# A change to a kernel

A Trainium2 kernel in Tile for eight cores. Each change is traced through the code before it is run; then its result is given, and at the end why.

## The inputs

From the reference program:

~~~python
kernel_name = 'mk_macaron_d2_jaxref_r8_bb349e'
~~~

The reference program's inputs, by name, type and shape, before any split over the cores:

~~~text
L0_attn_x: bfloat16 [16, 256, 128]
L0_attn_W_theta: bfloat16 [32, 128]
L0_attn_W_phi: bfloat16 [32, 128]
L0_attn_W_g: bfloat16 [128, 128]
L0_ffn_w1_w: bfloat16 [512, 128]
L0_ffn_w1_s: bfloat16 [512]
L0_ffn_w2_w: bfloat16 [512, 128]
L0_ffn_w2_s: bfloat16 [512]
L0_ffn_h1_w: bfloat16 [512, 512]
L0_ffn_h1_s: bfloat16 [512]
L0_ffn_h2_w: bfloat16 [512, 512]
L0_ffn_h2_s: bfloat16 [512]
L0_ffn_w3_w: bfloat16 [128, 512]
L0_ffn_w3_s: bfloat16 [128]
L1_attn_W_Q: bfloat16 [128, 128]
L1_attn_W_K: bfloat16 [128, 128]
L1_attn_W_V: bfloat16 [128, 128]
L1_attn_W_O: bfloat16 [128, 128]
L1_ffn_Wr: bfloat16 [8, 128]
L1_ffn_A: bfloat16 [8, 64, 128]
L1_ffn_Bw: bfloat16 [8, 128, 64]
~~~

## The kernel

This version passes the check below.

~~~python
import numpy as np
import ml_dtypes
from concourse import mybir
BF = mybir.dt.bfloat16
F32 = mybir.dt.float32
I32 = mybir.dt.int32
ACT = mybir.ActivationFunctionType
OP = mybir.AluOpType
AX = mybir.AxisListType
_SHARD = ("core_a", "core_b", "hbm")
SCALE = float(1.0 / np.sqrt(8.0))
SAFE = 75.0 * 75.0 * 8.0
def input_shard_spec():
    return {"L0_attn_x": (_SHARD, None, None)}
def _consts():
    p = np.arange(128)
    ident = np.eye(128)
    rot = np.zeros((128, 128))
    rot[p[1::2], p[0::2]] = -1.0
    rot[p[0::2], p[1::2]] = 1.0
    mneg = np.where(p[None, :] > p[:, None], -1e30, 0.0)
    blk = (p[None, :] // 8 == p[:, None] // 8).astype(np.float32)
    sel = np.repeat(p[:, None, None] % 32 == np.arange(4)[None, :, None], 128, axis=2).reshape(128, 512)
    b = np.concatenate([ident, rot, blk, np.zeros((128, 128)), mneg, sel], axis=1).astype(ml_dtypes.bfloat16)
    onehot = 0.25 * (p[:, None] // 16 == np.arange(8)[None, :])
    half = (p[:, None] // 8 % 4 == np.arange(4)[None, :])
    k = (p % 8) // 2
    inv = 10000.0 ** (-2.0 * k / 8.0)
    ang = np.arange(256)[None, :] * inv[:, None]
    f = np.concatenate([onehot, half, np.cos(ang), np.sin(ang)], axis=1).astype(np.float32)
    return b, f
def kernel(tc, ins, outs):
    nc = tc.nc
    out = outs[0]
    cb_np, cf_np = _consts()
    cb_d = nc.inline_tensor(cb_np, name="cbf")
    cf_d = nc.inline_tensor(cf_np, name="cff")
    with (
        tc.sbuf_pool(name="wp", bufs=1) as wp,
        tc.sbuf_pool(name="ap", bufs=2) as sp,
        tc.psum_pool(name="rp", bufs=1) as rp,
        tc.psum_pool(name="pp", bufs=6) as pp,
    ):
        def psum(dt=F32):
            return pp.tile([128, 512 if dt == F32 else 1024], dt, name="ps", tag="ps")
        x_sb = wp.tile([128, 4, 128], BF, name="x_sb")
        idt = wp.tile([128, 128], BF, name="idt")
        cb = wp.tile([128, 1152], BF, name="cb")
        cf = wp.tile([128, 524], F32, name="cf")
        sc = wp.tile([128, 17], BF, name="sc")
        w1n = wp.tile([128, 4, 128], BF, name="w1n")
        w2n = wp.tile([128, 4, 128], BF, name="w2n")
        h1n = wp.tile([128, 4, 512], BF, name="h1n")
        h2n = wp.tile([128, 4, 512], BF, name="h2n")
        w3n = wp.tile([128, 512], BF, name="w3n")
        wth = wp.tile([128, 128], BF, name="wth")
        wph = wp.tile([128, 128], BF, name="wph")
        wgn = wp.tile([128, 128], BF, name="wgn")
        wqn = wp.tile([128, 4, 128], BF, name="wqn")
        ann = wp.tile([128, 4, 128], BF, name="ann")
        bwn = wp.tile([128, 8, 64], BF, name="bwn")
        wrn = wp.tile([128, 128], BF, name="wrn")
        nmT = [wp.tile([128, 256], BF, name=f"nmT{b}") for b in range(2)]
        vag = [wp.tile([128, 2, 16, 9], BF, name=f"vag{b}") for b in range(2)]
        ident = idt[:]
        rot, blk = cb[:, 128:256], cb[:, 256:384]
        mneg = cb[:, 384:640]
        sel = cb[:, 640:1152].rearrange("p (j s) -> p j s", j=4)
        onehot, m4 = cf[:, 0:8], cf[:, 8:12]
        cossin = cf[:, 12:524]
        neghalf = wp.tile([128, 2], F32, name="neghalf")
        rows4 = lambda a: a[:, :].rearrange("(p t) i -> p t i", t=4)
        scol = lambda n: ins[f"L0_ffn_{n}_s"][:].rearrange("(p t) -> p t", t=4)
        nc.sync.dma_start(out=x_sb[:].rearrange("p (b t) f -> p b t f", b=2),
                          in_=ins["L0_attn_x"][:, :, :].rearrange("b (p t) f -> p b t f", p=128))
        nc.scalar.dma_start(out=sc[:, 0:4], in_=scol("w1"))
        nc.sync.dma_start(out=w1n[:], in_=rows4(ins["L0_ffn_w1_w"]))
        nc.scalar.dma_start(out=sc[:, 4:8], in_=scol("w2"))
        nc.scalar.dma_start(out=w2n[:], in_=rows4(ins["L0_ffn_w2_w"]))
        nc.sync.dma_start(out=h1n[:], in_=rows4(ins["L0_ffn_h1_w"]))
        nc.scalar.dma_start(out=sc[:, 8:12], in_=scol("h1"))
        nc.scalar.dma_start(out=sc[:, 12:16], in_=scol("h2"))
        nc.sync.dma_start(out=h2n[:], in_=rows4(ins["L0_ffn_h2_w"]))
        nc.scalar.dma_start(out=sc[:, 16:17], in_=ins["L0_ffn_w3_s"][:].rearrange("(t p) -> p t", p=128))
        nc.sync.dma_start(out=w3n[:], in_=ins["L0_ffn_w3_w"][:, :])
        one = wp.tile([128, 128], BF, name="one")
        nc.gpsimd.memset(one[:], 1.0)
        nc.gpsimd.affine_select(out=idt[:], in_=one[:], pattern=[[1, 128]], compare_op=OP.is_equal,
                                fill=0.0, base=0, channel_multiplier=-1)
        nc.vector.memset(neghalf[:], -0.5)
        for t in (wth, wph, wrn):
            nc.gpsimd.memset(t[:], 0.0)
        def late_loads():
            nc.gpsimd.dma_start(out=wgn[:], in_=ins["L0_attn_W_g"][:, :])
            nc.gpsimd.dma_start(out=wph[0:32, :], in_=ins["L0_attn_W_phi"][:, :])
            nc.gpsimd.dma_start(out=wth[0:32, :], in_=ins["L0_attn_W_theta"][:, :])
            nc.sync.dma_start(out=cb[:], in_=cb_d[:, :])
            nc.sync.dma_start(out=ann[:], in_=ins["L1_ffn_A"][:, :, :].rearrange("e r h -> (e r) h").rearrange("(p t) h -> p t h", t=4))
            nc.sync.dma_start(out=bwn[:], in_=ins["L1_ffn_Bw"][:, :, :].rearrange("e h r -> h e r"))
            nc.gpsimd.dma_start(out=wrn[0:8, :], in_=ins["L1_ffn_Wr"][:, :])
            for i, n in enumerate("QKVO"):
                nc.sync.dma_start(out=wqn[:, i, :], in_=ins[f"L1_attn_W_{n}"][:, :])
            nc.sync.dma_start(out=cf[:], in_=cf_d[:, :])
            for b in range(2):
                nc.gpsimd.memset(nmT[b][:], 0.0)
                nc.gpsimd.memset(vag[b][:, :, :, 8:9], 1.0)
        resid = [rp.tile([128, 512], F32, name=f"resid{b}") for b in range(2)]
        def load_resid(b):
            for t in range(2):
                nc.tensor.matmul(resid[b][:, 128 * t:128 * t + 128], lhsT=ident, rhs=x_sb[:, 2 * b + t, :],
                                 start=(t == 0), stop=False, skip_group_check=True)
        def accum(b, t, lhsT, rhs):
            nc.tensor.matmul(resid[b][:, 128 * t:128 * t + 128], lhsT=lhsT, rhs=rhs,
                             start=False, stop=False, skip_group_check=True)
        def layernorm(b, src=None, natural=False):
            st = sp.tile([128, 2, 6], F32, name="st")
            mv = sp.tile([128, 2, 2], F32, name="mv")
            rs = sp.tile([128, 2], F32, name="rs")
            ve = sp.tile([128, 2], F32, name="ve")
            xc = sp.tile([128, 2, 128], F32, name="xc")
            xt = sp.tile([128, 2, 128], BF, name="xt")
            xn = sp.tile([128, 256], BF, name="xn", bufs=4)
            if src is None:
                src = [resid[b][:, 128 * t:128 * t + 128] for t in range(2)]
            for t in range(2):
                nc.vector.bn_stats(st[:, t, :], src[t])
            for t in range(2):
                nc.vector.bn_aggr(mv[:, t, :], st[:, t, :])
            nc.vector.tensor_scalar(ve[:], mv[:, :, 1], 1e-5, None, OP.add)
            nc.gpsimd.tensor_tensor(rs[:], ve[:], neghalf[:], OP.pow)
            for t in range(2):
                nc.vector.tensor_scalar(xc[:, t, :], src[t], mv[:, t, 0:1], None, OP.subtract)
            for t in range(2):
                nc.vector.tensor_scalar(xt[:, t, :], xc[:, t, :], rs[:, t:t + 1], None, OP.mult)
            ps = psum(BF)
            for t in range(2):
                nc.tensor.transpose(ps[:, 128 * t:128 * t + 128], xt[:, t, :], ident)
            if natural:
                nc.vector.tensor_copy(xn[:].rearrange("f (p t) -> f t p", t=2), ps[:, 0:256].rearrange("f (t p) -> f t p", t=2))
            else:
                nc.vector.tensor_copy(xn[:], ps[:, 0:256])
            return xn
        dg = wp.tile([128, 17, 128], BF, name="dg")
        wT = wp.tile([128, 8, 128], BF, name="wT")
        h1T = wp.tile([128, 4, 512], BF, name="h1T")
        h2T = wp.tile([128, 4, 512], BF, name="h2T")
        w3T = wp.tile([128, 4, 128], BF, name="w3T")
        wgT = wp.tile([128, 256], BF, name="wgT")
        wtT = wp.tile([128, 128], BF, name="wtT")
        bwT = wp.tile([128, 4, 128], BF, name="bwT")
        woT = wp.tile([128, 2, 128], BF, name="woT")
        wrT = wp.tile([128, 8], BF, name="wrT")
        wqT = wp.tile([128, 4, 128], BF, name="wqT")
        flat = lambda a: a.rearrange("p a b -> p (a b)")
        vcopy = nc.vector.tensor_copy
        scopy = nc.scalar.copy
        def diag(col, n):
            nc.vector.tensor_tensor(dg[:, col:col + n, :], idt[:].rearrange("p (o f) -> p o f", o=1).to_broadcast([128, n, 128]),
                                    sc[:, col:col + n].rearrange("p (n o) -> p n o", o=1).to_broadcast([128, n, 128]), OP.mult)
        def scaled_T(blocks, cols, dst, copy):
            ps = psum()
            for i, (blk_, c) in enumerate(zip(blocks, cols)):
                nc.tensor.matmul(ps[:, 128 * i:128 * i + 128], lhsT=blk_, rhs=dg[:, c, :], start=True, stop=True)
            copy(dst, ps[:, 0:128 * len(blocks)])
        shalf = lambda o, i: nc.scalar.mul(o, i, 0.5)
        def prep_w1():
            diag(0, 4)
            scaled_T([w1n[:, t, :] for t in range(4)], range(4), flat(wT[:, 0:4, :]), vcopy)
        def prep_w2():
            diag(4, 4)
            scaled_T([w2n[:, t, :] for t in range(4)], range(4, 8), flat(wT[:, 4:8, :]), shalf)
        def prep_h(nat, col, dst, copies):
            diag(col, 4)
            for k in range(4):
                scaled_T([nat[:, t, k::4] for t in range(4)], range(col, col + 4), dst[:, k, :], copies[k])
        def prep_w3():
            diag(16, 1)
            scaled_T([w3n[:, t::4] for t in range(4)], [16] * 4, flat(w3T[:]), shalf)
        def prep_a1():
            ps = psum(BF)
            for t, w in enumerate((wph, wgn, wth)):
                nc.tensor.transpose(ps[:, 128 * t:128 * t + 128], w[:], ident)
            nc.scalar.copy(wgT[:], ps[:, 0:256])
            nc.scalar.copy(wtT[:], ps[:, 256:384])
        def prep_l1():
            ps = psum(BF)
            bf = bwn[:].rearrange("p e r -> p (e r)")
            for t in range(4):
                nc.tensor.transpose(ps[:, 128 * t:128 * t + 128], bf[:, t::4], ident)
            for t, w in enumerate((wqn[:, 2, :], wqn[:, 3, :], wrn[:])):
                nc.tensor.transpose(ps[:, 512 + 128 * t:640 + 128 * t], w, ident)
            nc.scalar.copy(flat(bwT[:]), ps[:, 0:512])
            nc.scalar.copy(flat(woT[:]), ps[:, 512:768])
            nc.scalar.copy(wrT[:], ps[:, 768:776])
            pq = psum()
            for i in range(2):
                nc.tensor.matmul(pq[:, 256 * i:256 * i + 128], lhsT=wqn[:, i, :], rhs=ident, start=True, stop=True)
                nc.tensor.matmul(pq[:, 256 * i + 128:256 * i + 256], lhsT=wqn[:, i, :], rhs=rot, start=True, stop=True)
            nc.scalar.copy(flat(wqT[:]), pq[:])
        def ffn(xn, b):
            g = sp.tile([128, 4, 256], BF, name="g")
            for hf in range(2):
                pa, pb = psum(), psum()
                for i in range(2):
                    nc.tensor.matmul(pa[:, 256 * i:256 * i + 256], lhsT=wT[:, 2 * hf + i, :], rhs=xn[:], start=True, stop=True)
                for i in range(2):
                    nc.tensor.matmul(pb[:, 256 * i:256 * i + 256], lhsT=wT[:, 4 + 2 * hf + i, :], rhs=xn[:], start=True, stop=True)
                th = sp.tile([128, 512], F32, name="th", bufs=4)
                nc.scalar.activation(th[:], pa[:], ACT.Tanh, scale=0.5)
                nc.vector.scalar_tensor_tensor(th[:], th[:], 1.0, pa[:], OP.add, OP.mult)
                nc.vector.tensor_tensor(flat(g[:, 2 * hf:2 * hf + 2, :]), th[:], pb[:], OP.mult)
            def layer(src, wt, name):
                dst = sp.tile([128, 4, 256], BF, name=name)
                ps = [psum(), psum()]
                for kp in range(2):
                    for hf in range(2):
                        for kt in (2 * kp, 2 * kp + 1):
                            for i in range(2):
                                m = 2 * hf + i
                                nc.tensor.matmul(ps[hf][:, 256 * i:256 * i + 256], lhsT=wt[:, kt, 128 * m:128 * m + 128],
                                                 rhs=src[:, kt, :], start=(kt == 0 and i == 0), stop=(kt == 3), skip_group_check=True)
                        if kp == 1:
                            nc.scalar.activation(flat(dst[:, 2 * hf:2 * hf + 2, :]), ps[hf][:], ACT.Gelu)
                return dst
            a1 = layer(g, h1T, "a1")
            a2 = layer(a1, h2T, "a2")
            for kp in range(2):
                for t in range(2):
                    for kt in (2 * kp, 2 * kp + 1):
                        accum(b, t, a2[:, kt, 128 * t:128 * t + 128], w3T[:, kt, :])
        def attn1(xn, b):
            ps = psum()
            for t in range(2):
                nc.tensor.matmul(ps[:, 256 * t:256 * t + 256], lhsT=xn[:, 128 * t:128 * t + 128], rhs=wgT[:], start=True, stop=True)
            pg = sp.tile([128, 2, 256], BF, name="pg")
            nc.vector.tensor_copy(pg[:, 0, :], ps[:, 0:256])
            nc.scalar.copy(pg[:, 1, :], ps[:, 256:512])
            ps2 = psum()
            nc.tensor.matmul(ps2[:, 0:256], lhsT=wtT[:], rhs=xn[:], start=True, stop=True)
            tht = sp.tile([128, 256], BF, name="tht")
            nc.scalar.copy(tht[:], ps2[:, 0:256])
            ps3 = psum()
            for t in range(2):
                nc.tensor.matmul(ps3[:, 0:128], lhsT=pg[:, t, 0:128], rhs=pg[:, t, 128:256], start=(t == 0), stop=(t == 1))
            mm = sp.tile([128, 128], BF, name="mm")
            nc.vector.tensor_scalar(mm[:], ps3[:, 0:128], float(1.0 / np.sqrt(128.0)), None, OP.mult)
            for t in range(2):
                accum(b, t, tht[:, 128 * t:128 * t + 128], mm[:])
        def moe(xn, b):
            ps = psum()
            lg = ps[:, 0:8]
            nc.tensor.matmul(lg, lhsT=xn[:, 0:1].to_broadcast([128, 128]), rhs=wrT[:], start=True, stop=True)
            mx = sp.tile([128, 8], F32, name="mx")
            nc.vector.max(mx[:], lg)
            nm = sp.tile([128, 1], F32, name="nm")
            nc.vector.tensor_scalar(nm[:], mx[:, 0:1], mx[:, 1:2], -0.5, OP.add, OP.mult)
            tg = sp.tile([128, 8], F32, name="tg")
            nc.scalar.activation(tg[:], lg, ACT.Tanh, bias=nm[:])
            gm = sp.tile([128, 8], F32, name="gm")
            nc.vector.scalar_tensor_tensor(gm[:], lg, mx[:, 1:2], onehot, OP.is_ge, OP.mult)
            gs = sp.tile([128, 8], F32, name="gs")
            gate = sp.tile([128, 1], F32, name="gate")
            nc.vector.scalar_tensor_tensor(gs[:], tg[:], 1.0, gm[:], OP.add, OP.mult, accum_out=gate[:])
            bg = sp.tile([128, 4, 128], BF, name="bg")
            nc.vector.tensor_scalar(flat(bg[:]), flat(bwT[:]), gate[:], None, OP.mult)
            ps = psum()
            for t in range(4):
                nc.tensor.matmul(ps[:, 0:128], lhsT=ann[:, t, :], rhs=bg[:, t, :], start=(t == 0), stop=(t == 3))
            wm = sp.tile([128, 128], BF, name="wm")
            nc.vector.scalar_tensor_tensor(wm[:], ident, 0.5, ps[:, 0:128], OP.mult, OP.add)
            for t in range(2):
                accum(b, t, xn[:, 128 * t:128 * t + 128], wm[:])
        qk = [wp.tile([128, 2, 256], BF, name=f"qk{b}") for b in range(2)]
        km = [wp.tile([128, 4, 256], BF, name=f"km{b}") for b in range(2)]
        def qkv(xn, b):
            sq = sp.tile([128, 2, 256], BF, name="sqk")
            for i in range(2):
                ps = psum()
                for r in range(2):
                    nc.tensor.matmul(ps[:, 256 * r:256 * r + 256], lhsT=wqT[:, 2 * i + r, :], rhs=xn[:], start=True, stop=True)
                nc.scalar.square(sq[:, i, :], ps[:, 0:256])
                tmp = sp.tile([128, 512], F32, name="ropet")
                nc.vector.tensor_tensor(tmp[:], ps[:], cossin, OP.mult)
                nc.vector.tensor_tensor(qk[b][:, i, :], tmp[:, 0:256], tmp[:, 256:512], OP.add)
            pn = psum()
            nc.tensor.matmul(pn[:], lhsT=blk, rhs=flat(sq[:]), start=True, stop=True)
            nrm = sp.tile([128, 2], F32, name="nrm")
            nc.vector.tensor_reduce(nrm[:], pn[:].rearrange("p (i s) -> p i s", i=2), AX.X, OP.max)
            prb = sp.tile([128, 1], BF, name="prb")
            nc.vector.tensor_tensor(prb[:], nrm[:, 0:1], nrm[:, 1:2], OP.mult)
            pt = psum(BF)
            nc.tensor.transpose(pt[0:1, 0:128], prb[:], ident)
            bound = sp.tile([1, 1], F32, name="bound")
            nc.vector.tensor_reduce(bound[:], pt[0:1, 0:128], AX.X, OP.max)
            safe = sp.tile([1, 1], I32, name="safe")
            nc.vector.tensor_scalar(safe[:], bound[:], SAFE, None, OP.is_le)
            for j in range(4):
                nc.vector.tensor_scalar(km[b][:, j, :], qk[b][:, 1, :], m4[:, j:j + 1], None, OP.mult)
            pv = psum()
            for t in range(2):
                nc.tensor.matmul(pv[:, 128 * t:128 * t + 128], lhsT=xn[:, 128 * t:128 * t + 128], rhs=woT[:, 0, :], start=True, stop=True)
            nc.scalar.copy(vag[b][:, :, :, 0:8], pv[:, 0:256].rearrange("p (t h d) -> p t h d", t=2, d=8))
            rv = nc.values_load(safe[:], min_val=0, max_val=1)
            with tc.If(rv == 0):
                true_max(b)
        def true_max(b):
            mx = sp.tile([128, 2, 128], BF, name="mx1")
            nc.vector.memset(mx[:], 0.0)
            for g in range(4):
                r = slice(32 * g, 32 * g + 32)
                for j0, nj, qt in ((0, 4, 0), (0, 2, 1), (2, 2, 1)):
                    nk = 128 * (qt + 1)
                    ps = psum()
                    nc.tensor.matmul(ps[:], lhsT=ident, rhs=mneg[:, 256 - nk:256].rearrange("p (o s) -> p o s", o=1).to_broadcast([128, nj, nk]),
                                     start=True, stop=False, skip_group_check=True)
                    nc.tensor.matmul(ps[:], lhsT=qk[b][r, 0, 128 * qt:128 * qt + 128], rhs=km[b][r, j0:j0 + nj, 0:nk],
                                     start=False, stop=True, skip_group_check=True)
                    nc.vector.tensor_reduce(mx[:, qt, 32 * g + j0:32 * g + j0 + nj], ps[:].rearrange("p (j k) -> p j k", j=nj), AX.X, OP.max)
            pt = psum(BF)
            for t in range(2):
                nc.tensor.transpose(pt[:, 128 * t:128 * t + 128], mx[:, t, :], ident)
            nc.vector.tensor_scalar(nmT[b][:], pt[:, 0:256], -1.0, None, OP.mult)
        blocks = ((0, 0), (1, 1), (0, 1))
        on = [wp.tile([128, 2, 16, 8], BF, name=f"on{b}") for b in range(2)]
        def softmax_v(b):
            po = psum()
            first = True
            for kt, qt in blocks:
                pt = sp.tile([128, 16, 128], BF, name=f"p{kt}{qt}")
                banks = [psum() for _ in range(4)]
                for j in range(4):
                    for g in range(4):
                        r = slice(32 * g, 32 * g + 32)
                        o = banks[g][:, 128 * j:128 * j + 128]
                        nc.tensor.matmul(o, lhsT=sel[r, j, :], rhs=nmT[b][r, 128 * qt:128 * qt + 128], start=True, stop=False)
                    for g in range(4):
                        r = slice(32 * g, 32 * g + 32)
                        o = banks[g][:, 128 * j:128 * j + 128]
                        nc.tensor.matmul(o, lhsT=km[b][r, j, 128 * kt:128 * kt + 128],
                                         rhs=qk[b][r, 0, 128 * qt:128 * qt + 128], start=False, stop=True)
                for g in range(4):
                    dst = pt[:, 4 * g:4 * g + 4, :]
                    nc.scalar.activation(dst, banks[g][:].rearrange("p (j k) -> p j k", j=4), ACT.Exp, scale=SCALE)
                    if kt == qt:
                        nc.gpsimd.affine_select(out=dst, in_=dst, pattern=[[0, 4], [1, 128]], compare_op=OP.is_ge,
                                                fill=0.0, base=0, channel_multiplier=-1)
                for h in range(16):
                    nc.tensor.matmul(po[:, 256 * qt + 9 * h:256 * qt + 9 * h + 9], lhsT=pt[:, h, :], rhs=vag[b][:, kt, h, :],
                                     start=first, stop=False, skip_group_check=True)
                    first = False
            po4 = po[:].rearrange("p (t s) -> p t s", t=2)[:, :, 0:144].rearrange("p t (h d) -> p t h d", d=9)
            rec = sp.tile([128, 2, 16, 1], F32, name="rec")
            for t in range(2):
                nc.vector.reciprocal(rec[:, t], po4[:, t, :, 8:9])
                nc.vector.tensor_tensor(on[b][:, t], po4[:, t, :, 0:8], rec[:, t].to_broadcast([128, 16, 8]), OP.mult)
        def wo(b):
            pt2 = psum(BF)
            for t in range(2):
                nc.tensor.transpose(pt2[:, 128 * t:128 * t + 128], on[b][:, t].rearrange("p h d -> p (h d)"), ident)
            oT = sp.tile([128, 256], BF, name="oT")
            nc.vector.tensor_copy(oT[:], pt2[:, 0:256])
            for t in range(2):
                accum(b, t, oT[:, t::2], woT[:, 1, :])
        mine = wp.tile([128, 2, 256], BF, name="mine")
        every = wp.tile([128, 2, 8, 256], BF, name="every")
        def finish_batch(b):
            wo(b)
            moe(layernorm(b), b)
            nc.vector.tensor_copy(mine[:, b, :], resid[b][:, 0:256])
        xn0 = layernorm(0, [x_sb[:, t, :] for t in range(2)])
        prep_w1()
        prep_w2()
        prep_h(h1n, 8, h1T, (vcopy, scopy, vcopy, scopy))
        xn1 = layernorm(1, [x_sb[:, 2 + t, :] for t in range(2)])
        prep_h(h2n, 12, h2T, (scopy, vcopy, scopy, vcopy))
        load_resid(0)
        load_resid(1)
        prep_w3()
        late_loads()
        ffn(xn0, 0)
        prep_a1()
        attn1(layernorm(0), 0)
        ffn(xn1, 1)
        ffn(layernorm(0), 0)
        attn1(layernorm(1), 1)
        prep_l1()
        moe(layernorm(0), 0)
        qkv(layernorm(0, natural=True), 0)
        ffn(layernorm(1), 1)
        moe(layernorm(1), 1)
        softmax_v(0)
        qkv(layernorm(1, natural=True), 1)
        finish_batch(0)
        softmax_v(1)
        finish_batch(1)
        with tc.collective(replica_groups=[list(range(8))], shared_outs=[every[:, 0], every[:, 1]], sems=2) as cc:
            for b in range(2):
                recv = cc.sems[b]
                cc.remote_dma_broadcast_einops(every[:, b], mine[:, b, :], remote_sem=recv, repeat="R p f -> S p R f")
            for b in range(2):
                cc.wait_inc(cc.sems[b], 16, acquire=[every[:, b]])
                nc.sync.dma_start(out=out[:, :, :].rearrange("(r b) (p t) f -> p b r (t f)", r=8, p=128)[:, b], in_=every[:, b])
~~~

## The check

Each version is built for the chip and then run in the instruction-level simulator with its race detector on. The run must end, and the outputs must be finite and agree with the reference within bounds. A version can fail by a data race, a semaphore race, a deadlock, NaN or inf, wrong values, a read of memory that it has not written, or a refusal by the build. The simulator fills memory that was never written with NaN and refuses most reads of bytes that still belong to an earlier tile. Tile gives a tile its slot at its first write; tiles of one tag take their slots in the order in which the code first writes them, while other ready work may be reordered; a deadlock over slots is found when the kernel is built. The race detector takes semaphore waits and drains, with what follows from them, as order. Queue order serves between TensorE's matmuls and transposes, except in the row-tile case below; on another engine it does not order a compute instruction's write after an earlier compute instruction's read, whatever the distance. It also counts as data races, when nothing orders them, two engines on one PSUM bank and 32-partition quadrant, reads included; two matmuls from different row tiles of one tiling mode into one bank and quadrant; and two Pool instructions in which different Q7 cores both read or both write the same 16 partitions, the cores being counted from each operand's start partition. A wait on an engine's compute instruction covers its earlier compute instructions. Most reads of SBUF or PSUM bytes last written under another tensor's name are refused, padding included.

## Change 1, to the kernel above

~~~diff
--- before.py
+++ after.py
@@ -37,9 +37,9 @@
     cf_d = nc.inline_tensor(cf_np, name="cff")
     with (
         tc.sbuf_pool(name="wp", bufs=1) as wp,
-        tc.sbuf_pool(name="ap", bufs=2) as sp,
+        tc.sbuf_pool(name="ap", bufs=3) as sp,
         tc.psum_pool(name="rp", bufs=1) as rp,
-        tc.psum_pool(name="pp", bufs=6) as pp,
+        tc.psum_pool(name="pp", bufs=7) as pp,
     ):
         def psum(dt=F32):
             return pp.tile([128, 512 if dt == F32 else 1024], dt, name="ps", tag="ps")
@@ -73,24 +73,24 @@
         scol = lambda n: ins[f"L0_ffn_{n}_s"][:].rearrange("(p t) -> p t", t=4)
         nc.sync.dma_start(out=x_sb[:].rearrange("p (b t) f -> p b t f", b=2),
                           in_=ins["L0_attn_x"][:, :, :].rearrange("b (p t) f -> p b t f", p=128))
-        nc.scalar.dma_start(out=sc[:, 0:4], in_=scol("w1"))
+        for i, n in enumerate(("w1", "w2", "h1", "h2")):
+            nc.scalar.dma_start(out=sc[:, 4 * i:4 * i + 4], in_=scol(n))
+        nc.scalar.dma_start(out=sc[:, 16:17], in_=ins["L0_ffn_w3_s"][:].rearrange("(t p) -> p t", p=128))
         nc.sync.dma_start(out=w1n[:], in_=rows4(ins["L0_ffn_w1_w"]))
-        nc.scalar.dma_start(out=sc[:, 4:8], in_=scol("w2"))
-        nc.scalar.dma_start(out=w2n[:], in_=rows4(ins["L0_ffn_w2_w"]))
+        nc.sync.dma_start(out=w2n[:], in_=rows4(ins["L0_ffn_w2_w"]))
         nc.sync.dma_start(out=h1n[:], in_=rows4(ins["L0_ffn_h1_w"]))
-        nc.scalar.dma_start(out=sc[:, 8:12], in_=scol("h1"))
-        nc.scalar.dma_start(out=sc[:, 12:16], in_=scol("h2"))
         nc.sync.dma_start(out=h2n[:], in_=rows4(ins["L0_ffn_h2_w"]))
-        nc.scalar.dma_start(out=sc[:, 16:17], in_=ins["L0_ffn_w3_s"][:].rearrange("(t p) -> p t", p=128))
         nc.sync.dma_start(out=w3n[:], in_=ins["L0_ffn_w3_w"][:, :])
         one = wp.tile([128, 128], BF, name="one")
         nc.gpsimd.memset(one[:], 1.0)
         nc.gpsimd.affine_select(out=idt[:], in_=one[:], pattern=[[1, 128]], compare_op=OP.is_equal,
                                 fill=0.0, base=0, channel_multiplier=-1)
         nc.vector.memset(neghalf[:], -0.5)
-        for t in (wth, wph, wrn):
-            nc.gpsimd.memset(t[:], 0.0)
+        warm = wp.tile([128, 1], BF, name="warm")
+        nc.scalar.activation(warm[:], neghalf[:, 0:1], ACT.Gelu)
         def late_loads():
+            for t in (wth, wph, wrn):
+                nc.gpsimd.memset(t[:], 0.0)
             nc.gpsimd.dma_start(out=wgn[:], in_=ins["L0_attn_W_g"][:, :])
             nc.gpsimd.dma_start(out=wph[0:32, :], in_=ins["L0_attn_W_phi"][:, :])
             nc.gpsimd.dma_start(out=wth[0:32, :], in_=ins["L0_attn_W_theta"][:, :])
@@ -104,14 +104,12 @@
             for b in range(2):
                 nc.gpsimd.memset(nmT[b][:], 0.0)
                 nc.gpsimd.memset(vag[b][:, :, :, 8:9], 1.0)
-        resid = [rp.tile([128, 512], F32, name=f"resid{b}") for b in range(2)]
-        def load_resid(b):
-            for t in range(2):
-                nc.tensor.matmul(resid[b][:, 128 * t:128 * t + 128], lhsT=ident, rhs=x_sb[:, 2 * b + t, :],
-                                 start=(t == 0), stop=False, skip_group_check=True)
+        resid = rp.tile([128, 4, 128], F32, name="resid")
+        def load_resid():
+            for i in range(4):
+                nc.tensor.matmul(resid[:, i, :], lhsT=ident, rhs=x_sb[:, i, :], start=(i == 0), stop=False, skip_group_check=True)
         def accum(b, t, lhsT, rhs):
-            nc.tensor.matmul(resid[b][:, 128 * t:128 * t + 128], lhsT=lhsT, rhs=rhs,
-                             start=False, stop=False, skip_group_check=True)
+            nc.tensor.matmul(resid[:, 2 * b + t, :], lhsT=lhsT, rhs=rhs, start=False, stop=False, skip_group_check=True)
         def layernorm(b, src=None, natural=False):
             st = sp.tile([128, 2, 6], F32, name="st")
             mv = sp.tile([128, 2, 2], F32, name="mv")
@@ -121,24 +119,30 @@
             xt = sp.tile([128, 2, 128], BF, name="xt")
             xn = sp.tile([128, 256], BF, name="xn", bufs=4)
             if src is None:
-                src = [resid[b][:, 128 * t:128 * t + 128] for t in range(2)]
+                src = [resid[:, 2 * b + t, :] for t in range(2)]
             for t in range(2):
                 nc.vector.bn_stats(st[:, t, :], src[t])
+            yield 0.4
             for t in range(2):
                 nc.vector.bn_aggr(mv[:, t, :], st[:, t, :])
             nc.vector.tensor_scalar(ve[:], mv[:, :, 1], 1e-5, None, OP.add)
             nc.gpsimd.tensor_tensor(rs[:], ve[:], neghalf[:], OP.pow)
+            yield 0.4
             for t in range(2):
                 nc.vector.tensor_scalar(xc[:, t, :], src[t], mv[:, t, 0:1], None, OP.subtract)
+            yield 0.75
             for t in range(2):
                 nc.vector.tensor_scalar(xt[:, t, :], xc[:, t, :], rs[:, t:t + 1], None, OP.mult)
+            yield 0.45
             ps = psum(BF)
             for t in range(2):
                 nc.tensor.transpose(ps[:, 128 * t:128 * t + 128], xt[:, t, :], ident)
+            yield 0.35
             if natural:
                 nc.vector.tensor_copy(xn[:].rearrange("f (p t) -> f t p", t=2), ps[:, 0:256].rearrange("f (t p) -> f t p", t=2))
             else:
                 nc.vector.tensor_copy(xn[:], ps[:, 0:256])
+            yield 0.35
             return xn
         dg = wp.tile([128, 17, 128], BF, name="dg")
         wT = wp.tile([128, 8, 128], BF, name="wT")
@@ -154,8 +158,8 @@
         flat = lambda a: a.rearrange("p a b -> p (a b)")
         vcopy = nc.vector.tensor_copy
         scopy = nc.scalar.copy
-        def diag(col, n):
-            nc.vector.tensor_tensor(dg[:, col:col + n, :], idt[:].rearrange("p (o f) -> p o f", o=1).to_broadcast([128, n, 128]),
+        def diag(eng, col, n):
+            eng.tensor_tensor(dg[:, col:col + n, :], idt[:].rearrange("p (o f) -> p o f", o=1).to_broadcast([128, n, 128]),
                                     sc[:, col:col + n].rearrange("p (n o) -> p n o", o=1).to_broadcast([128, n, 128]), OP.mult)
         def scaled_T(blocks, cols, dst, copy):
             ps = psum()
@@ -163,18 +167,11 @@
                 nc.tensor.matmul(ps[:, 128 * i:128 * i + 128], lhsT=blk_, rhs=dg[:, c, :], start=True, stop=True)
             copy(dst, ps[:, 0:128 * len(blocks)])
         shalf = lambda o, i: nc.scalar.mul(o, i, 0.5)
-        def prep_w1():
-            diag(0, 4)
-            scaled_T([w1n[:, t, :] for t in range(4)], range(4), flat(wT[:, 0:4, :]), vcopy)
-        def prep_w2():
-            diag(4, 4)
-            scaled_T([w2n[:, t, :] for t in range(4)], range(4, 8), flat(wT[:, 4:8, :]), shalf)
-        def prep_h(nat, col, dst, copies):
-            diag(col, 4)
-            for k in range(4):
-                scaled_T([nat[:, t, k::4] for t in range(4)], range(col, col + 4), dst[:, k, :], copies[k])
+        def prep_w(nat, col, dst, copy):
+            scaled_T([nat[:, t, :] for t in range(4)], range(col, col + 4), dst, copy)
+        def prep_h(nat, col, dst, k, copy):
+            scaled_T([nat[:, t, k::4] for t in range(4)], range(col, col + 4), dst[:, k, :], copy)
         def prep_w3():
-            diag(16, 1)
             scaled_T([w3n[:, t::4] for t in range(4)], [16] * 4, flat(w3T[:]), shalf)
         def prep_a1():
             ps = psum(BF)
@@ -197,120 +194,160 @@
                 nc.tensor.matmul(pq[:, 256 * i:256 * i + 128], lhsT=wqn[:, i, :], rhs=ident, start=True, stop=True)
                 nc.tensor.matmul(pq[:, 256 * i + 128:256 * i + 256], lhsT=wqn[:, i, :], rhs=rot, start=True, stop=True)
             nc.scalar.copy(flat(wqT[:]), pq[:])
-        def ffn(xn, b):
+        def ffn(xn, b, mid=()):
+            mid = iter(mid)
             g = sp.tile([128, 4, 256], BF, name="g")
+            pab = []
             for hf in range(2):
                 pa, pb = psum(), psum()
-                for i in range(2):
-                    nc.tensor.matmul(pa[:, 256 * i:256 * i + 256], lhsT=wT[:, 2 * hf + i, :], rhs=xn[:], start=True, stop=True)
-                for i in range(2):
-                    nc.tensor.matmul(pb[:, 256 * i:256 * i + 256], lhsT=wT[:, 4 + 2 * hf + i, :], rhs=xn[:], start=True, stop=True)
-                th = sp.tile([128, 512], F32, name="th", bufs=4)
+                for p_, o in ((pa, 0), (pb, 4)):
+                    for i in range(2):
+                        nc.tensor.matmul(p_[:, 256 * i:256 * i + 256], lhsT=wT[:, o + 2 * hf + i, :], rhs=xn[:], start=True, stop=True)
+                pab.append((pa, pb))
+                if hf == 0:
+                    yield 0.4
+                th = sp.tile([128, 512], F32, name="th")
                 nc.scalar.activation(th[:], pa[:], ACT.Tanh, scale=0.5)
+                if hf == 0:
+                    yield 0.2
+                pab[hf] += (th,)
+            yield 0.45
+            for hf in range(2):
+                pa, pb, th = pab[hf]
                 nc.vector.scalar_tensor_tensor(th[:], th[:], 1.0, pa[:], OP.add, OP.mult)
+                yield 0.6
                 nc.vector.tensor_tensor(flat(g[:, 2 * hf:2 * hf + 2, :]), th[:], pb[:], OP.mult)
-            def layer(src, wt, name):
-                dst = sp.tile([128, 4, 256], BF, name=name)
+                yield 0.6
+                next(mid, lambda: None)()
+            def layer(src, wt, name, ps, first, act):
+                dst = sp.tile([128, 4, 256], BF, name=name) if first else None
+                for hf in range(2):
+                    for kt in ((0, 1) if first else (2, 3)):
+                        for i in range(2):
+                            m = 2 * hf + i
+                            nc.tensor.matmul(ps[hf][:, 256 * i:256 * i + 256], lhsT=wt[:, kt, 128 * m:128 * m + 128],
+                                             rhs=src[:, kt, :], start=(kt == 0 and i == 0), stop=(kt == 3), skip_group_check=True)
+                    if not first:
+                        nc.scalar.activation(flat(act[:, 2 * hf:2 * hf + 2, :]), ps[hf][:], ACT.Gelu)
+                    yield 0.5
+                return dst
+            src = g
+            for wt, name in ((h1T, "a1"), (h2T, "a2")):
                 ps = [psum(), psum()]
-                for kp in range(2):
-                    for hf in range(2):
-                        for kt in (2 * kp, 2 * kp + 1):
-                            for i in range(2):
-                                m = 2 * hf + i
-                                nc.tensor.matmul(ps[hf][:, 256 * i:256 * i + 256], lhsT=wt[:, kt, 128 * m:128 * m + 128],
-                                                 rhs=src[:, kt, :], start=(kt == 0 and i == 0), stop=(kt == 3), skip_group_check=True)
-                        if kp == 1:
-                            nc.scalar.activation(flat(dst[:, 2 * hf:2 * hf + 2, :]), ps[hf][:], ACT.Gelu)
-                return dst
-            a1 = layer(g, h1T, "a1")
-            a2 = layer(a1, h2T, "a2")
+                dst = yield from layer(src, wt, name, ps, True, None)
+                yield from layer(src, wt, name, ps, False, dst)
+                next(mid, lambda: None)()
+                yield 0.3
+                src = dst
             for kp in range(2):
                 for t in range(2):
                     for kt in (2 * kp, 2 * kp + 1):
-                        accum(b, t, a2[:, kt, 128 * t:128 * t + 128], w3T[:, kt, :])
+                        accum(b, t, src[:, kt, 128 * t:128 * t + 128], w3T[:, kt, :])
+                yield 0.45
         def attn1(xn, b):
-            ps = psum()
+            ps, ps2 = psum(), psum()
             for t in range(2):
                 nc.tensor.matmul(ps[:, 256 * t:256 * t + 256], lhsT=xn[:, 128 * t:128 * t + 128], rhs=wgT[:], start=True, stop=True)
+            nc.tensor.matmul(ps2[:, 0:256], lhsT=wtT[:], rhs=xn[:], start=True, stop=True)
+            yield 0.4
             pg = sp.tile([128, 2, 256], BF, name="pg")
             nc.vector.tensor_copy(pg[:, 0, :], ps[:, 0:256])
             nc.scalar.copy(pg[:, 1, :], ps[:, 256:512])
-            ps2 = psum()
-            nc.tensor.matmul(ps2[:, 0:256], lhsT=wtT[:], rhs=xn[:], start=True, stop=True)
             tht = sp.tile([128, 256], BF, name="tht")
             nc.scalar.copy(tht[:], ps2[:, 0:256])
+            yield 0.5
             ps3 = psum()
             for t in range(2):
                 nc.tensor.matmul(ps3[:, 0:128], lhsT=pg[:, t, 0:128], rhs=pg[:, t, 128:256], start=(t == 0), stop=(t == 1))
+            yield 0.35
             mm = sp.tile([128, 128], BF, name="mm")
             nc.vector.tensor_scalar(mm[:], ps3[:, 0:128], float(1.0 / np.sqrt(128.0)), None, OP.mult)
+            yield 0.35
             for t in range(2):
                 accum(b, t, tht[:, 128 * t:128 * t + 128], mm[:])
+            yield 0.35
         def moe(xn, b):
             ps = psum()
             lg = ps[:, 0:8]
             nc.tensor.matmul(lg, lhsT=xn[:, 0:1].to_broadcast([128, 128]), rhs=wrT[:], start=True, stop=True)
+            yield 0.25
             mx = sp.tile([128, 8], F32, name="mx")
             nc.vector.max(mx[:], lg)
             nm = sp.tile([128, 1], F32, name="nm")
             nc.vector.tensor_scalar(nm[:], mx[:, 0:1], mx[:, 1:2], -0.5, OP.add, OP.mult)
+            yield 0.4
             tg = sp.tile([128, 8], F32, name="tg")
             nc.scalar.activation(tg[:], lg, ACT.Tanh, bias=nm[:])
             gm = sp.tile([128, 8], F32, name="gm")
             nc.vector.scalar_tensor_tensor(gm[:], lg, mx[:, 1:2], onehot, OP.is_ge, OP.mult)
+            yield 0.35
             gs = sp.tile([128, 8], F32, name="gs")
             gate = sp.tile([128, 1], F32, name="gate")
             nc.vector.scalar_tensor_tensor(gs[:], tg[:], 1.0, gm[:], OP.add, OP.mult, accum_out=gate[:])
+            yield 0.2
             bg = sp.tile([128, 4, 128], BF, name="bg")
             nc.vector.tensor_scalar(flat(bg[:]), flat(bwT[:]), gate[:], None, OP.mult)
+            yield 0.4
             ps = psum()
             for t in range(4):
                 nc.tensor.matmul(ps[:, 0:128], lhsT=ann[:, t, :], rhs=bg[:, t, :], start=(t == 0), stop=(t == 3))
+            yield 0.55
             wm = sp.tile([128, 128], BF, name="wm")
             nc.vector.scalar_tensor_tensor(wm[:], ident, 0.5, ps[:, 0:128], OP.mult, OP.add)
+            yield 0.35
             for t in range(2):
                 accum(b, t, xn[:, 128 * t:128 * t + 128], wm[:])
+            yield 0.35
         qk = [wp.tile([128, 2, 256], BF, name=f"qk{b}") for b in range(2)]
         km = [wp.tile([128, 4, 256], BF, name=f"km{b}") for b in range(2)]
         def qkv(xn, b):
             sq = sp.tile([128, 2, 256], BF, name="sqk")
+            pss = [psum(), psum()]
             for i in range(2):
-                ps = psum()
                 for r in range(2):
-                    nc.tensor.matmul(ps[:, 256 * r:256 * r + 256], lhsT=wqT[:, 2 * i + r, :], rhs=xn[:], start=True, stop=True)
-                nc.scalar.square(sq[:, i, :], ps[:, 0:256])
-                tmp = sp.tile([128, 512], F32, name="ropet")
-                nc.vector.tensor_tensor(tmp[:], ps[:], cossin, OP.mult)
-                nc.vector.tensor_tensor(qk[b][:, i, :], tmp[:, 0:256], tmp[:, 256:512], OP.add)
+                    nc.tensor.matmul(pss[i][:, 256 * r:256 * r + 256], lhsT=wqT[:, 2 * i + r, :], rhs=xn[:], start=True, stop=True)
+            yield 0.4
+            tmps = [sp.tile([128, 512], F32, name="ropet") for _ in range(2)]
+            for i in range(2):
+                nc.scalar.square(sq[:, i, :], pss[i][:, 0:256])
+                nc.vector.tensor_tensor(tmps[i][:], pss[i][:], cossin, OP.mult)
+                yield 0.5
             pn = psum()
             nc.tensor.matmul(pn[:], lhsT=blk, rhs=flat(sq[:]), start=True, stop=True)
+            pv = psum()
+            for t in range(2):
+                nc.tensor.matmul(pv[:, 128 * t:128 * t + 128], lhsT=xn[:, 128 * t:128 * t + 128], rhs=woT[:, 0, :], start=True, stop=True)
+            nc.vector.tensor_tensor(qk[b][:, 1, :], tmps[1][:, 0:256], tmps[1][:, 256:512], OP.add)
+            nc.scalar.copy(vag[b][:, :, :, 0:8], pv[:, 0:256].rearrange("p (t h d) -> p t h d", t=2, d=8))
+            yield 0.4
             nrm = sp.tile([128, 2], F32, name="nrm")
             nc.vector.tensor_reduce(nrm[:], pn[:].rearrange("p (i s) -> p i s", i=2), AX.X, OP.max)
+            yield 0.6
             prb = sp.tile([128, 1], BF, name="prb")
             nc.vector.tensor_tensor(prb[:], nrm[:, 0:1], nrm[:, 1:2], OP.mult)
             pt = psum(BF)
             nc.tensor.transpose(pt[0:1, 0:128], prb[:], ident)
+            nc.vector.tensor_tensor(qk[b][:, 0, :], tmps[0][:, 0:256], tmps[0][:, 256:512], OP.add)
+            yield 0.4
             bound = sp.tile([1, 1], F32, name="bound")
             nc.vector.tensor_reduce(bound[:], pt[0:1, 0:128], AX.X, OP.max)
             safe = sp.tile([1, 1], I32, name="safe")
             nc.vector.tensor_scalar(safe[:], bound[:], SAFE, None, OP.is_le)
             for j in range(4):
                 nc.vector.tensor_scalar(km[b][:, j, :], qk[b][:, 1, :], m4[:, j:j + 1], None, OP.mult)
-            pv = psum()
-            for t in range(2):
-                nc.tensor.matmul(pv[:, 128 * t:128 * t + 128], lhsT=xn[:, 128 * t:128 * t + 128], rhs=woT[:, 0, :], start=True, stop=True)
-            nc.scalar.copy(vag[b][:, :, :, 0:8], pv[:, 0:256].rearrange("p (t h d) -> p t h d", t=2, d=8))
+            yield 0.9
             rv = nc.values_load(safe[:], min_val=0, max_val=1)
             with tc.If(rv == 0):
                 true_max(b)
+            yield 0.6
         def true_max(b):
             mx = sp.tile([128, 2, 128], BF, name="mx1")
             nc.vector.memset(mx[:], 0.0)
+            ps = psum()
             for g in range(4):
                 r = slice(32 * g, 32 * g + 32)
                 for j0, nj, qt in ((0, 4, 0), (0, 2, 1), (2, 2, 1)):
                     nk = 128 * (qt + 1)
-                    ps = psum()
                     nc.tensor.matmul(ps[:], lhsT=ident, rhs=mneg[:, 256 - nk:256].rearrange("p (o s) -> p o s", o=1).to_broadcast([128, nj, nk]),
                                      start=True, stop=False, skip_group_check=True)
                     nc.tensor.matmul(ps[:], lhsT=qk[b][r, 0, 128 * qt:128 * qt + 128], rhs=km[b][r, j0:j0 + nj, 0:nk],
@@ -320,83 +357,150 @@
             for t in range(2):
                 nc.tensor.transpose(pt[:, 128 * t:128 * t + 128], mx[:, t, :], ident)
             nc.vector.tensor_scalar(nmT[b][:], pt[:, 0:256], -1.0, None, OP.mult)
-        blocks = ((0, 0), (1, 1), (0, 1))
         on = [wp.tile([128, 2, 16, 8], BF, name=f"on{b}") for b in range(2)]
         def softmax_v(b):
             po = psum()
-            first = True
-            for kt, qt in blocks:
-                pt = sp.tile([128, 16, 128], BF, name=f"p{kt}{qt}")
-                banks = [psum() for _ in range(4)]
+            started = []
+            def scores(pt, kt, qt, gp):
+                banks = [psum(), psum()]
+                gs = (2 * gp, 2 * gp + 1)
                 for j in range(4):
-                    for g in range(4):
-                        r = slice(32 * g, 32 * g + 32)
-                        o = banks[g][:, 128 * j:128 * j + 128]
-                        nc.tensor.matmul(o, lhsT=sel[r, j, :], rhs=nmT[b][r, 128 * qt:128 * qt + 128], start=True, stop=False)
-                    for g in range(4):
-                        r = slice(32 * g, 32 * g + 32)
-                        o = banks[g][:, 128 * j:128 * j + 128]
-                        nc.tensor.matmul(o, lhsT=km[b][r, j, 128 * kt:128 * kt + 128],
-                                         rhs=qk[b][r, 0, 128 * qt:128 * qt + 128], start=False, stop=True)
-                for g in range(4):
+                    for s_ in range(2):
+                        for g in gs:
+                            r = slice(32 * g, 32 * g + 32)
+                            o = banks[g - 2 * gp][:, 128 * j:128 * j + 128]
+                            if s_ == 0:
+                                nc.tensor.matmul(o, lhsT=sel[r, j, :], rhs=nmT[b][r, 128 * qt:128 * qt + 128], start=True, stop=False)
+                            else:
+                                nc.tensor.matmul(o, lhsT=km[b][r, j, 128 * kt:128 * kt + 128],
+                                                 rhs=qk[b][r, 0, 128 * qt:128 * qt + 128], start=False, stop=True)
+                for g in gs:
                     dst = pt[:, 4 * g:4 * g + 4, :]
-                    nc.scalar.activation(dst, banks[g][:].rearrange("p (j k) -> p j k", j=4), ACT.Exp, scale=SCALE)
+                    nc.scalar.activation(dst, banks[g - 2 * gp][:].rearrange("p (j k) -> p j k", j=4), ACT.Exp, scale=SCALE)
                     if kt == qt:
                         nc.gpsimd.affine_select(out=dst, in_=dst, pattern=[[0, 4], [1, 128]], compare_op=OP.is_ge,
                                                 fill=0.0, base=0, channel_multiplier=-1)
-                for h in range(16):
+            def av(pt, kt, qt, hs=range(16)):
+                for h in hs:
                     nc.tensor.matmul(po[:, 256 * qt + 9 * h:256 * qt + 9 * h + 9], lhsT=pt[:, h, :], rhs=vag[b][:, kt, h, :],
-                                     start=first, stop=False, skip_group_check=True)
-                    first = False
+                                     start=not started, stop=False, skip_group_check=True)
+                    started.append(1)
+            pt2 = psum(BF)
+            oT = sp.tile([128, 256], BF, name="oT")
             po4 = po[:].rearrange("p (t s) -> p t s", t=2)[:, :, 0:144].rearrange("p t (h d) -> p t h d", d=9)
             rec = sp.tile([128, 2, 16, 1], F32, name="rec")
-            for t in range(2):
+            def norm(t):
                 nc.vector.reciprocal(rec[:, t], po4[:, t, :, 8:9])
                 nc.vector.tensor_tensor(on[b][:, t], po4[:, t, :, 0:8], rec[:, t].to_broadcast([128, 16, 8]), OP.mult)
-        def wo(b):
-            pt2 = psum(BF)
-            for t in range(2):
+                yield 0.6
                 nc.tensor.transpose(pt2[:, 128 * t:128 * t + 128], on[b][:, t].rearrange("p h d -> p (h d)"), ident)
-            oT = sp.tile([128, 256], BF, name="oT")
-            nc.vector.tensor_copy(oT[:], pt2[:, 0:256])
+                yield 0.3
+                nc.vector.tensor_copy(oT[:, 128 * t:128 * t + 128], pt2[:, 128 * t:128 * t + 128])
+                yield 0.25
+            pts = {n: sp.tile([128, 16, 128], BF, name=f"p{n}", bufs=2) for n in ("00", "11", "01")}
+            scores(pts["00"], 0, 0, 0)
+            yield 0.95
+            scores(pts["00"], 0, 0, 1)
+            yield 0.95
+            scores(pts["11"], 1, 1, 0)
+            yield 0.95
+            scores(pts["11"], 1, 1, 1)
+            yield 0.95
+            av(pts["00"], 0, 0)
+            scores(pts["01"], 0, 1, 0)
+            yield 0.6
+            yield from norm(0)
+            scores(pts["01"], 0, 1, 1)
+            yield 0.5
+            av(pts["11"], 1, 1)
+            av(pts["01"], 0, 1, range(8))
+            yield 1.4
+            av(pts["01"], 0, 1, range(8, 16))
+            yield 0.5
+            yield from norm(1)
             for t in range(2):
                 accum(b, t, oT[:, t::2], woT[:, 1, :])
+            yield 0.35
         mine = wp.tile([128, 2, 256], BF, name="mine")
         every = wp.tile([128, 2, 8, 256], BF, name="every")
-        def finish_batch(b):
-            wo(b)
-            moe(layernorm(b), b)
-            nc.vector.tensor_copy(mine[:, b, :], resid[b][:, 0:256])
-        xn0 = layernorm(0, [x_sb[:, t, :] for t in range(2)])
-        prep_w1()
-        prep_w2()
-        prep_h(h1n, 8, h1T, (vcopy, scopy, vcopy, scopy))
-        xn1 = layernorm(1, [x_sb[:, 2 + t, :] for t in range(2)])
-        prep_h(h2n, 12, h2T, (scopy, vcopy, scopy, vcopy))
-        load_resid(0)
-        load_resid(1)
-        prep_w3()
-        late_loads()
-        ffn(xn0, 0)
-        prep_a1()
-        attn1(layernorm(0), 0)
-        ffn(xn1, 1)
-        ffn(layernorm(0), 0)
-        attn1(layernorm(1), 1)
-        prep_l1()
-        moe(layernorm(0), 0)
-        qkv(layernorm(0, natural=True), 0)
-        ffn(layernorm(1), 1)
-        moe(layernorm(1), 1)
-        softmax_v(0)
-        qkv(layernorm(1, natural=True), 1)
-        finish_batch(0)
-        softmax_v(1)
-        finish_batch(1)
+        def send(b):
+            nc.vector.tensor_copy(mine[:, b, :], resid[:, 2 * b:2 * b + 2, :].rearrange("p t f -> p (t f)"))
+            cc.remote_dma_broadcast_einops(every[:, b], mine[:, b, :], remote_sem=cc.sems[b], repeat="R p f -> S p R f")
+        def startup():
+            nop = psum()
+            for _ in range(24):
+                nc.tensor.matmul(nop[:, 0:128], lhsT=ident, rhs=ident, start=True, stop=True)
+            load_resid()
+            ln0 = layernorm(0, [x_sb[:, t, :] for t in range(2)])
+            ln1 = layernorm(1, [x_sb[:, 2 + t, :] for t in range(2)])
+            for _ in range(3):
+                next(ln0)
+            diag(nc.vector, 0, 4)
+            diag(nc.gpsimd, 8, 4)
+            next(ln0)
+            diag(nc.vector, 4, 4)
+            next(ln0)
+            prep_w(w1n, 0, flat(wT[:, 0:4, :]), scopy)
+            prep_w(w2n, 4, flat(wT[:, 4:8, :]), shalf)
+            for _ in range(2):
+                next(ln1)
+            diag(nc.gpsimd, 12, 4)
+            next(ln0)
+            diag(nc.vector, 16, 1)
+            for _ in range(2):
+                next(ln1)
+            return ln0, ln1
+        def finish(gen):
+            try:
+                while True:
+                    next(gen)
+            except StopIteration as e:
+                return e.value
+        def chain0(ln):
+            xn = finish(ln)
+            prep_h(h1n, 8, h1T, 0, vcopy)
+            prep_h(h1n, 8, h1T, 1, scopy)
+            f = ffn(xn, 0, [lambda: (prep_h(h2n, 12, h2T, 0, scopy), prep_h(h2n, 12, h2T, 1, scopy)),
+                            lambda: (prep_h(h2n, 12, h2T, 2, vcopy), prep_h(h2n, 12, h2T, 3, scopy)), prep_w3, prep_a1])
+            yield next(f)
+            prep_h(h1n, 8, h1T, 2, vcopy)
+            prep_h(h1n, 8, h1T, 3, scopy)
+            yield from f
+            xn = yield from layernorm(0)
+            yield from attn1(xn, 0)
+            xn = yield from layernorm(0)
+            yield from ffn(xn, 0, [prep_l1])
+            yield from tail(0)
+        def chain1(ln):
+            xn = yield from ln
+            yield 7.0
+            yield from ffn(xn, 1)
+            xn = yield from layernorm(1)
+            yield from attn1(xn, 1)
+            xn = yield from layernorm(1)
+            yield from ffn(xn, 1)
+            yield from tail(1)
+        def tail(b):
+            xn = yield from layernorm(b)
+            yield from moe(xn, b)
+            xn = yield from layernorm(b, natural=True)
+            yield from qkv(xn, b)
+            yield from softmax_v(b)
+            xn = yield from layernorm(b)
+            yield from moe(xn, b)
+            send(b)
         with tc.collective(replica_groups=[list(range(8))], shared_outs=[every[:, 0], every[:, 1]], sems=2) as cc:
-            for b in range(2):
-                recv = cc.sems[b]
-                cc.remote_dma_broadcast_einops(every[:, b], mine[:, b, :], remote_sem=recv, repeat="R p f -> S p R f")
+            ET = mybir.EngineType
+            with tc.manual_schedule(engines={ET.PE, ET.Activation, ET.DVE, ET.Pool}):
+                lns = startup()
+                late_loads()
+                chains = [[0.0, 0, chain0(lns[0])], [0.5, 1, chain1(lns[1])]]
+                while chains:
+                    c = min(chains, key=lambda c: c[:2])
+                    try:
+                        c[0] += next(c[2])
+                    except StopIteration:
+                        chains.remove(c)
             for b in range(2):
                 cc.wait_inc(cc.sems[b], 16, acquire=[every[:, b]])
                 nc.sync.dma_start(out=out[:, :, :].rearrange("(r b) (p t) f -> p b r (t f)", r=8, p=128)[:, b], in_=every[:, b])
~~~

### Trace

1. Hunks, in order. `sp` bufs 2→3, `pp` 6→7 banks. DMA queues for `sc` and `w2n` are rearranged. New tile `warm`; the memsets of `wth`, `wph`, `wrn` move into `late_loads`. `resid` becomes one tile [128,4,128] F32 for both batches. `layernorm`, `ffn`, `attn1`, `moe`, `qkv` and `softmax_v` become generators. `diag` takes an engine; the `prep_*` helpers are split. `th` drops to 3 slots. `true_max` hoists one `ps`. `softmax_v` splits the scores into two-bank halves and normalises per query tile; `wo` is folded in. `send` copies and sends inside the collective. `startup`, `chain0`, `chain1`, `tail` and a merge loop run under `manual_schedule`.

2. Does PSUM fit? `resid` is 4*128*4 = 2048 bytes, one bank; `pp` has 7 banks of 2048 bytes (F32 512, BF 1024). That is 8 of 8 banks. SBUF growth: one more slot for roughly 20 KiB of tags, while `p00`, `p11`, `p01` stay at 2 slots (24 KiB). With the weights and `every` (8 KiB) the total is well below 208 KiB, so no exact sum is needed.

3. Does sharing one `resid` bank break accumulation? `load_resid` has `start=(i == 0)` only. The first matmul clears the bank's bits, and i = 1..3 then overwrite clear columns. All `accum` calls have `start=False` and come after, so each adds. The PSUM page of the Trainium skill describes this idiom: the start flag on the first matmul only, groups on disjoint columns.

4. Is there a bank conflict between `accum` for one batch and `bn_stats` or the subtract for the other? Both touch one bank from TensorE and VectorE. They lie in one tile, and same-bank pairs of two engines within one tensor are serialised by generated semaphores. `manual_schedule` fixes the order; nothing printed removes those waits. All `accum` operands use 128 partitions, so no second row tile enters that bank.

5. Generator counts. `layernorm` yields six times. `startup` advances `ln0` by 3+1+1+1 = 6, so its copy to `xn` is done and `finish` gets the return value. `ln1` is advanced 2+2 = 4, through the multiply; `chain1` does the transpose and copy. Both source `x_sb`, loaded by DMA.

6. Is each weight written before use in code order? `diag` covers columns 0 and 4 (VectorE), 8 and 12 (Pool), 16 (VectorE), all in `startup`. `wT` is filled there. `h1T` k=0,1 precede `ffn`; k=2,3 follow its first yield, before `layer`. `mid` 0 and 1 fill `h2T` before the second layer, `mid` 2 gives `w3T`, `mid` 3 gives `wgT` and `wtT` before `attn1`. `chain1` starts at 0.5, spends 0.7 and 7.0, and enters `ffn` at 8.2. In chain 0, `ffn` costs 3.45 up to `layer` and 2.3 per layer; `mid` 3 runs by about 7.75. `prep_l1` runs near 18.5, ahead of `moe` at about 28 and 36. `late_loads` precedes both chains and supplies `cb`, `cf`, `wrn` and `nmT`.

7. Pool `diag`: a two-input multiply on SBUF, all operands starting at partition 0, so the same cores hold the same partitions in every Pool instruction. Legal, with no cross-core read. The GpSimd `pow` is unchanged and also touches SBUF only.

8. Could the fixed order deadlock over `ps` slots? Costs: layernorm 2.7, `ffn` 8.95, `attn1` 1.95, `moe` 2.85, `qkv` 4.3, softmax 9.45. Chain 0 has `ffn` at 0–8.95 and 16.3–25.25, `qkv` at 33.5–37.8, softmax at 37.8–47.25. Chain 1 has `ffn` at 8.2–17.15 and 24.5–33.45, `qkv` at 41.7–46, softmax from 46. The four-bank phase of `ffn` (`pa`, `pb` twice) at 16.3 meets chain 1's accumulate or layernorm: 4+1 = 5. At 24.5 it meets chain 0's tail of `ffn` and then layernorm: 5. `prep_l1` at 18.5 sees `pa`, `pb` of hf=1 plus one transient plus perhaps one transpose: 4.

9. Softmax, middle trip: `po` and `pt2` are live, and `scores` writes two banks that its own exponentials read in the same call: 4. Chain 1's `qkv` beside it holds two of `pss`, or `pn` with `pv`, then `pt`: 2. Total 6 of 7. `pt2` is named early but takes its slot only at the transpose in `norm(0)`. No tile waits for a reader later in the order.

10. SBUF tags: `ropet` needs two at once from 3 slots, and the two `qkv` spans do not overlap. `th` needs two; chain 0's uses at 0–3.45 and 16.3–19.75 and chain 1's at 8.2–11.65 and 24.5–27.95 are apart. `xn` has 4 slots for two chains. No cycle.

11. `true_max`: is one `ps` for twelve trips a row-tile conflict? Trip g writes through the full-array `ident` and then row tile g; the reduce on VectorE reads all 512 columns, and the next trip's `start=True` write waits for that read. Row tile g+1 therefore follows g by a semaphore. The branch's two banks fit at 37.2, and beside chain 0's `po` and `pt2` at about 45.4.

12. Row tiles in `scores`: `banks[g - 2 * gp]` receives only slice g for both `sel` and `km`, so one bank sees one row tile. Reuse of the slot follows an exponential's read.

13. `po` flags: `start=not started` is true once, for block 00 head 0. `norm(0)` reads columns 0..143 after all 16 heads. Block 11 then writes 256+ over clear bits, and 01 adds heads 0..7 and 8..15. `norm(1)` follows. PE writes against the `norm(0)` read share the bank but also the tile, so they are ordered.

14. `oT` halves are both copied before `oT[:, t::2]` is read. `qk[:, 1]` is added before `km` reads it, `qk[:, 0]` before the branch and `scores`. `vag` gets columns 0..7 by the copy and column 8 by the memset. `layer` split: kt 0,1 for both hf, then 2,3, with `start=(kt == 0 and i == 0)`; the second region overwrites clear bits. `warm` reads `neghalf` after its memset.

15. `send`: `mine[:, b]` is written just before the broadcast from it; semaphore `cc.sems[b]` is separate per batch, and the waits for 16 are unchanged. Batch 1's write goes to the other half of `mine` while batch 0's send may be in flight. How `collective` handles a branch inside it, and which engine issues the send, is not printed.

16. Weighing: no fault was found. The riskiest new access is one batch's `accum` beside the other's reads in the shared `resid` bank, closed by `resid = rp.tile([128, 4, 128], F32, name="resid")` being one tile with bank-level ordering. What remains is the unseen behaviour of the collective around the branch and of the manual order. The forecast is a pass.

Verdict before the run: it passes the check (chance of passing: 77 in 100).

### Result

The version passed the check.

## Why change 1 passed

A near version deadlocked:

~~~text
concourse.bass_interp.DeadlockException: Deadlock detected!
Tile ps_1231 (needed by I-1228, BassTileConditionalBlock from kernel.py::340) is waiting for a slot of tag 'ps' (without tag= or offset=, a tile's tag is its name) of pool 'pp' (bufs=7); only 2 of that tag's slots are held (by ps_967, ps_968), but this control-flow block can't start until as many are free as its body uses.
If the tiles on a line above must be live at the same time, raise bufs= for their tag or give some of them another tag.
Core 0, ins I-1283, InstReciprocal from kernel.py::393 deadlocked waiting for instruction I-1228, BassTileConditionalBlock from kernel.py::340 to start in instruction I-1283
[cut]
~~~

From that version to this one:

~~~diff
--- before.py
+++ after.py
@@ -344,9 +344,9 @@
             mx = sp.tile([128, 2, 128], BF, name="mx1")
             nc.vector.memset(mx[:], 0.0)
+            ps = psum()
             for g in range(4):
                 r = slice(32 * g, 32 * g + 32)
                 for j0, nj, qt in ((0, 4, 0), (0, 2, 1), (2, 2, 1)):
                     nk = 128 * (qt + 1)
-                    ps = psum()
                     nc.tensor.matmul(ps[:], lhsT=ident, rhs=mneg[:, 256 - nk:256].rearrange("p (o s) -> p o s", o=1).to_broadcast([128, nj, nk]),
                                      start=True, stop=False, skip_group_check=True)
~~~

The likeliest place to break is the conditional block in `qkv`. The message states the rule: a control-flow block "can't start until as many are free as its body uses". Here `ps = psum()` stands before `for g in range(4)`, so the body names two `ps` tiles: that one, reused for twelve trips, and `pt`.

By the yields, batch 1's block comes at about 45.4. Batch 0's `norm(1)` starts at about 45.75, after the block in the fixed order. Batch 0's `po` and `pt2` then hold two of seven banks. Five can be free, and two suffice.

The near version called `psum()` in each trip: twelve tiles plus `pt`, thirteen. Only two slots were held, by ps_967 and ps_968 (likely `po` and `pt2`, named one after the other), yet the five others were too few; likely the block asked for all seven. `po` is freed only after I-1283, a reciprocal (likely `norm(1)`'s), which waited for I-1228 to start: a cycle.

The earlier kernel also had the call in the loop, with six banks. It was protected by code order: all of `softmax_v(0)` precedes `qkv(..., 1)`, so no `po` was live across a block, and no `manual_schedule` fixed an interleaving.

On a chip. No chip run of this version is shown, and a pass in the simulator leaves that open.

The trace in hindsight. Step 11 decided it: "The branch's two banks fit" beside `po` and `pt2` at about 45.4. Recounted: 41.7 + 3.7 = 45.4, and 2 + 2 is within 7. It did not state that the block must have its slots before it starts, and step 16 put the main risk in `resid` instead of here.

False: step 2, "roughly 20 KiB of tags"; the tags that gain a slot sum to about 15 KiB before padding. The conclusion stands.

Step 15 left the collective around a branch unseen and step 16 added the manual order; the pass settles both for the simulator only.

To carry over. When chains are interleaved in a fixed order around a Tile `If`, count the pool tiles its body names against the slots free while tiles whose readers come later are still held.
